# A change to a kernel

A Trainium2 kernel in raw Bass. Each change is traced through the code before it is run; then its result is given, and at the end why.

## The inputs

The reference program's inputs, by name, type and shape:

~~~text
x: float32 [32, 64, 1024]
cond_128: float32 [32, 128]
L0_cond_W0: float32 [128, 128]
L0_cond_b0: float32 [128]
L0_cond_W1: float32 [128, 128]
L0_cond_b1: float32 [128]
L0_cond_W2: float32 [128, 8]
L0_cond_b2: float32 [8]
L0_cond_weight: float32 [8, 64, 64, 1]
L0_cond_bias_k: float32 [8, 64]
L0_ffn_W_base: float32 [1024, 1024]
L0_ffn_gate_W: float32 [8, 1024]
L0_ffn_A: float32 [8, 8, 1024]
L0_ffn_B: float32 [8, 1024, 8]
~~~

## The kernel

This version passes the check below. Parts that the changes do not touch are left out, as marked.

~~~python
import concourse.bass as bass
from concourse import mybir
from contextlib import ExitStack
F32 = mybir.dt.float32
F32R = mybir.dt.float32r
U32 = mybir.dt.uint32
I32 = mybir.dt.int32
ACT = mybir.ActivationFunctionType
ALU = mybir.AluOpType
AX = mybir.AxisListType
P = 128
BATCH, CH, D = 32, 64, 1024
TOK = BATCH * CH
TILES = TOK // P
PAIRS = TILES // 2
KC = D // P
K = 8
E, R = 8, 8
ER = E * R
SCALING = 2.0
HID = 128
GZ = E + ER
OG = P // K // 2
NG = CH // OG
REP = P // K
AGG_BANK = 2
GS = 160
NAT = 4
G = 3
WIDTH = [364, 366, 366]
FIRST = [0, 364, 730]
NCOL = GZ + D
assert sum(WIDTH) == NCOL
SKIP = [GZ, 0, 0]
OUT0 = [0, WIDTH[0] - GZ, WIDTH[0] - GZ + WIDTH[1]]
OUTN = [WIDTH[0] - GZ, WIDTH[1], WIDTH[2]]
C_EMB, C_W0, C_W1, C_W2 = 0, 32, 160, 288
C_B0, C_B1, C_B2 = 296, 297, 298
C_MLP = 306
C_BK = 306
C_WL = C_BK + P
C_ALL = C_WL + NG * P
PC = 2
PIECES = G * KC // PC
PER_G = KC // PC
def build(nc, x, xt, wext, wn, bt, small, out):
    x_t = x.rearrange("b c h -> (b c) h").rearrange("(t p) h -> t p h", p=P)
    out_t = out.rearrange("b c h -> (b c) h").rearrange("(t p) h -> t p h", p=P)
    with ExitStack() as ctx:
        def sb(name, shape, dt=F32):
            return ctx.enter_context(nc.sbuf_tensor(name, shape, dt))
        def ps(name):
            return ctx.enter_context(nc.psum_tensor(name, [P, 512], F32))
        def sem(name):
            return ctx.enter_context(nc.semaphore(name))
# ... lines 56 to 62 left out
        w_sum = sb("w_sum", [P, NCOL])
        b_hi = sb("b_hi", [P, D], F32R)
        b_lo = sb("b_lo", [P, D], F32R)
        xt_raw = sb("xt_raw", [P, 2, D])
        xt_hi = sb("xt_hi", [P, 2, D], F32R)
        xt_lo = sb("xt_lo", [P, 2, D], F32R)
        x_nat = sb("x_nat", [P, 2, D])
# ... lines 70 to 75 left out
        bias = sb("bias", [P, TILES])
# ... lines 77 to 90 left out
        ident = sb("ident", [P, P])
# ... lines 92 to 101 left out
        weight = sb("weight", [P, 2])
        gate_a = sb("gate_a", [P, E])
        gate = sb("gate", [P, E])
        lora = sb("lora", [P, ER])
        lora_split = sb("lora_split", [P, 2, ER], F32R)
        lora_t = sb("lora_t", [P, P], F32R)
        z_ps = [ps(f"z_ps{g}") for g in range(G)]
        o_ps = [ps(f"o_ps{g}") for g in range(G)]
        t_ps = ps("t_ps")
        s_ps = ps("s_ps")
        mlp_loaded = sem("mlp_loaded")
        par_loaded = sem("par_loaded")
        bt_loaded = sem("bt_loaded")
# ... lines 115 to 117 left out
        xn_loaded = [sem("xn_loaded_even"), sem("xn_loaded_odd")]
        w_loaded = [sem(f"w_loaded{n}") for n in range(PIECES)]
        out_stored = [sem("out_stored_even"), sem("out_stored_odd")]
        consts = sem("consts")
# ... lines 122 to 124 left out
        expert_ready = sem("expert_ready")
# ... lines 126 to 137 left out
        w_hi_ready = sem("w_hi_ready")
        w_lo_ready = sem("w_lo_ready")
        g_part_ready = sem("g_part_ready")
        g_sum_mm = sem("g_sum_mm")
        g_sum_ready = sem("g_sum_ready")
        late_biased = sem("late_biased")
        wn_loaded = [sem(f"wn_loaded{n}") for n in range(NAT)]
        r_step = sem("r_step")
        diag_step = sem("diag_step")
        sum_mm = sem("sum_mm")
        sum_ready = sem("sum_ready")
        b_hi_ready = sem("b_hi_ready")
        b_lo_ready = sem("b_lo_ready")
        x_hi_ready = sem("x_hi_ready")
        x_lo_ready = sem("x_lo_ready")
        x0_hi_ready = sem("x0_hi_ready")
        x1_hi_ready = sem("x1_hi_ready")
        x01_lo_ready = sem("x01_lo_ready")
        x_biased = sem("x_biased")
        z_done = sem("z_done")
        z_hi_ready = sem("z_hi_ready")
        z_lo_ready = sem("z_lo_ready")
        blk_hi_ready = sem("blk_hi_ready")
        blk_lo_ready = sem("blk_lo_ready")
        o_done = sem("o_done")
        gate_step = sem("gate_step")
        ratio_ready = sem("ratio_ready")
        lora_t_mm = sem("lora_t_mm")
        lora_t_ready = sem("lora_t_ready")
        main_done = sem("main_done")
        evacuated = sem("evacuated")
        GATE_STEPS = 13
        Z_FIRST = [(0, 0), (1, 0), (0, 1), (0, 2), (1, 1), (1, 2)]
        agg_banks = [o_ps[1], o_ps[2], t_ps, z_ps[2]]
        def w_cols(w, g, k):
            at = KC * FIRST[g] + k * WIDTH[g]
            return w[:, at:at + WIDTH[g]]
        def piece(w, n):
            g, q = n // PER_G, n % PER_G
            at = KC * FIRST[g] + q * PC * WIDTH[g]
            return w[:, at:at + PC * WIDTH[g]]
        def x_half(half):
            return slice(half * D // 2, (half + 1) * D // 2)
        def z_at(t, g):
            return o_ps[0] if isinstance(t, int) and (t, g) == (0, 0) else z_ps[g]
        def z_place(t, g):
            if isinstance(t, int) and (t, g) in Z_FIRST:
                return Z_FIRST.index((t, g)) + 1
            return G * t + g + 1
        def z_cols(z, g):
            return z[:, FIRST[g]:FIRST[g] + WIDTH[g]]
        block = ctx.enter_context(nc.Block())
        @block.sync
        def _(sp):
            def load_xt(t, parity):
                sp.dma_start(xt_raw[:, parity, :], xt[t]).then_inc(xt_loaded[parity], 16)
            def load_xn(t, parity):
                sp.dma_start(x_nat[:, parity, :], x_t[t]).then_inc(xn_loaded[parity], 16)
            sp.dma_start(par[:, 0:C_MLP], small[:, 0:C_MLP]).then_inc(mlp_loaded, 16)
            def load_x01(t, half):
                cols = x_half(half)
                sp.dma_start(xt_raw[:, t, cols], xt[t][:, cols]).then_inc((x0_loaded, x1_loaded)[t][half], 16)
            def load_w(n):
                sp.dma_start(piece(w_raw, n), piece(wext, n)).then_inc(w_loaded[n], 16)
# ... lines 202 to 208 left out
            load_w(3)
            sp.dma_start(par[:, C_MLP:C_ALL], small[:, C_MLP:C_ALL]).then_inc(par_loaded, 16)
            for n in range(PER_G, PIECES):
                load_w(n)
            for half in range(2):
                sp.dma_start(out_sb[half * ER:(half + 1) * ER, 0, :], bt).then_inc(bt_loaded, 16)
            sp.wait_ge(x01_lo_ready, 3)
            load_xt(2, 0)
            load_xn(0, 0)
            load_xn(1, 1)
            def load_wn(n):
                sp.dma_start(w_nat[:, n % NAT, :], wn[n * P:(n + 1) * P, :]).then_inc(wn_loaded[n % NAT], 16)
            for n in range(NAT):
                load_wn(n)
            sp.wait_ge(x01_lo_ready, 4)
            load_xt(3, 1)
            for n in range(NAT, KC):
                sp.wait_ge(r_step, n - NAT + 1)
                load_wn(n)
            def step(j, parity, load_t=True, load=True, keep=False):
                t = 2 * j + parity
                if load_t:
                    sp.wait_ge(x_lo_ready, t - 2)
                    load_xt(t + 1, 1 - parity)
                sp.wait_ge(evacuated, G * t)
                if not keep:
                    sp.dma_start(out_t[t - 1], out_sb[:, 1 - parity, :]).then_inc(out_stored[1 - parity], 16)
                if load:
                    load_xn(t + 1, 1 - parity)
            step(0, 1, load_t=False, keep=True)
            step(1, 0, load_t=False, keep=True)
            sp.wait_ge(x_lo_ready, 1)
            load_xt(4, 0)
            for t in range(2):
# ... lines 243 to 257 left out
        def _(pool):
            nc.gpsimd.memset(ones[:, :], 1.0).then_inc(consts, 1)
            nc.gpsimd.memset(ones_r[:, :].bitcast(F32), 1.0).then_inc(ones_ready, 1)
            nc.gpsimd.memset(ident32[:, :], 0.0).then_inc(consts, 1)
            nc.gpsimd.memset(group_mask[:, :], 1.0).then_inc(consts, 1)
            nc.gpsimd.memset(ident[:, :], 0.0).then_inc(consts, 1)
            nc.gpsimd.memset(ones_32[:, :], 1.0).then_inc(ones32_ready, 1)
            nc.gpsimd.memset(blk_hi[:, :, :].bitcast(U32), 0).then_inc(zeros_ready, 1)
            nc.gpsimd.memset(blk_lo[:, :, :].bitcast(U32), 0).then_inc(zeros_ready, 1)
            pool.wait_ge(consts, 4)
            nc.gpsimd.affine_select(out=ident32[:, :], in_=ident32[:, :], compare_op=ALU.not_equal, fill=1.0,
                                    base=0, pattern=[[-1, BATCH]], channel_multiplier=1).then_inc(consts, 1)
            nc.gpsimd.affine_select(out=group_mask[:, :], in_=group_mask[:, :], compare_op=ALU.is_ge, fill=0.0,
                                    base=0, pattern=[[-K, REP]], channel_multiplier=1).then_inc(consts, 1)
            pool.wait_ge(consts, 6)
            nc.gpsimd.affine_select(out=group_mask[:, :], in_=group_mask[:, :], compare_op=ALU.is_ge, fill=0.0,
                                    base=K - 1, pattern=[[K, REP]], channel_multiplier=-1).then_inc(consts, 1)
            nc.gpsimd.affine_select(out=ident[:, :], in_=ident[:, :], compare_op=ALU.not_equal, fill=1.0,
                                    base=0, pattern=[[-1, P]], channel_multiplier=1).then_inc(consts, 1)
            nc.gpsimd.iota(expert_i[:, :], pattern=[[1, E]], base=0, channel_multiplier=0).then_inc(consts, 1)
            pool.wait_ge(consts, 9)
            nc.gpsimd.tensor_copy(expert_no[:, :], expert_i[:, :]).then_inc(expert_ready, 1)
            def x_low(t, parity):
                pool.wait_ge(x_hi_ready, t)
                nc.gpsimd.tensor_tensor(xt_lo[:, parity, :], xt_raw[:, parity, :],
                                        xt_hi[:, parity, :].bitcast(F32), ALU.subtract).then_inc(x_lo_ready, 1)
            def diagonal(n):
                pool.wait_ge(r_step, n + 1)
                nc.gpsimd.tensor_scalar(r_diag[:, n, :], ident[:, :], r_col[:, n:n + 1], None,
                                        ALU.mult).then_inc(diag_step, 1)
            pool.wait_ge(consts, 8)
            for n in range(4):
                diagonal(n)
            x_low(2, 0)
            for n in range(4, KC):
                diagonal(n)
            x_low(3, 1)
            with pool.Fori(2, PAIRS) as j:
                x_low(2 * j, 0)
                x_low(2 * j + 1, 1)
        @block.scalar
        def _(act):
            def x1_high(half):
                cols = x_half(half)
                act.wait_ge(x1_loaded[half], 16)
                nc.scalar.activation(xt_hi[:, 1, cols], xt_raw[:, 1, cols],
                                     ACT.Copy).then_inc((x1_hi_ready, x_hi_ready)[half], 1)
            def x_high(j, parity, first=False):
                t = 2 * j + parity
                act.wait_ge(xt_loaded[parity], j * 16)
                act.wait_ge(z_done, z_place(0, G - 1) if first else G * (t - 1))
                nc.scalar.activation(xt_hi[:, parity, :], xt_raw[:, parity, :], ACT.Copy).then_inc(x_hi_ready, 1)
            def w_high(n):
                act.wait_ge(w_loaded[n], 16)
                nc.scalar.activation(piece(w_hi, n), piece(w_raw, n), ACT.Copy).then_inc(w_hi_ready, 1)
            def z_high(t, g, first=False):
                act.wait_ge(z_done, z_place(t, g))
                if not first:
                    act.wait_ge(o_done, G * (t - 1) + g + 1)
                nc.scalar.activation(z_cols(z_hi, g), z_at(t, g)[:, 0:WIDTH[g]], ACT.Copy).then_inc(z_hi_ready, 1)
            def block_high(t, parity, first=False):
                if not first:
                    act.wait_ge(o_done, G * (t - 1))
                for s in range(2):
                    rows = slice(CH * s, CH * (s + 1))
                    nc.scalar.activation(blk_hi[rows, parity, rows],
                                         agg[rows, bass.ds(t, 1), :].rearrange("p t c -> p (t c)"),
                                         ACT.Copy).then_inc(blk_hi_ready, 1)
            def row_sum(n):
                act.wait_ge(wn_loaded[n % NAT], 16 * (n // NAT + 1))
                nc.scalar.activation(w_nat[:, n % NAT, :], w_nat[:, n % NAT, :], ACT.Copy,
                                     accum_out=r_col[:, n:n + 1]).then_inc(r_step, 1)
            def sum_copy(h):
                act.wait_ge(sum_mm, h + 1)
                cols = x_half(h)
                nc.scalar.activation(w_sum[:, GZ + cols.start:GZ + cols.stop], s_ps[:, :],
                                     ACT.Copy).then_inc(sum_ready, 1)
            def step(j, parity, last=False, sums=False):
                t = 2 * j + parity
                z_high(t - 1, 2)
                act.wait_ge(lora_t_mm, t)
                nc.scalar.activation(lora_t[:, :], t_ps[:, 0:P], ACT.Copy).then_inc(lora_t_ready, 1)
                if sums:
                    sum_copy(0)
                if not last:
                    x_high(j + parity, 1 - parity)
                z_high(t, 0)
                block_high(t, parity)
                if last:
                    ratio_exp(t)
                    z_high(t, 1)
                else:
                    z_high(t, 1)
                    ratio_exp(t)
            def ratio_exp(t):
                act.wait_ge(gate_step, GATE_STEPS * t + 3)
                nc.scalar.activation(ratio[:, 0:1], top[:, 0:1], ACT.Exp, bias=top[:, 1:2],
                                     scale=-1.0).then_inc(ratio_ready, 1)
# ... lines 356 to 372 left out
            for g in range(NG // AGG_BANK):
                act.wait_ge(agg_mm, g + 1)
                n = AGG_BANK * OG
                src = agg_banks[g][:, 0:n * TILES].rearrange("p (o t) -> p t o", o=n)
                nc.scalar.activation(agg[:, :, n * g:n * (g + 1)], src, ACT.Copy).then_inc(agg_ready, 1)
            act.wait_ge(zeros_ready, 2)
            act.wait_ge(agg_ready, NG // AGG_BANK)
            block_high(0, 0, first=True)
            for n in range(2 * PER_G + 1, PIECES):
                w_high(n)
            z_high(0, 1, first=True)
            act.wait_ge(g_sum_mm, 1)
            nc.scalar.activation(w_sum[:, 0:GZ], s_ps[:, GS:GS + GZ], ACT.Copy).then_inc(g_sum_ready, 1)
            act.wait_ge(consts, 8)
            nc.scalar.activation(ident_r[:, :], ident[:, :], ACT.Copy).then_inc(ident_ready, 1)
            ratio_exp(0)
            act.wait_ge(bt_loaded, 32)
            nc.scalar.activation(b_hi[:, :], out_sb[:, 0, :], ACT.Copy).then_inc(b_hi_ready, 1)
            z_high(0, 2, first=True)
            x_high(1, 0, first=True)
            z_high(1, 0)
            row_sum(0)
            act.wait_ge(lora_t_mm, 1)
            nc.scalar.activation(lora_t[:, :], t_ps[:, 0:P], ACT.Copy).then_inc(lora_t_ready, 1)
            block_high(1, 1, first=True)
            row_sum(1)
            z_high(1, 1)
            row_sum(2)
            row_sum(3)
            ratio_exp(1)
# ... lines 403 to 408 left out
            step(1, 1)
            with act.Fori(2, PAIRS - 1) as j:
                step(j, 0)
                step(j, 1)
            step(PAIRS - 1, 0)
            step(PAIRS - 1, 1, last=True)
            act.wait_ge(lora_t_mm, TILES)
            nc.scalar.activation(lora_t[:, :], t_ps[:, 0:P], ACT.Copy).then_inc(lora_t_ready, 1)
            z_high(TILES - 1, 2)
        @block.vector
        def _(dve):
            def x_low(t, half):
                cols = x_half(half)
                nc.vector.tensor_tensor(xt_lo[:, t, cols], xt_raw[:, t, cols],
                                        xt_hi[:, t, cols].bitcast(F32), ALU.subtract).then_inc(x01_lo_ready, 1)
            def w_low(n):
                dve.wait_ge(w0_hi_ready if n == 0 else w_hi_ready, max(n, 1))
                nc.vector.tensor_tensor(piece(w_lo, n), piece(w_raw, n), piece(w_hi, n).bitcast(F32),
                                        ALU.subtract).then_inc(w_lo_ready, 1)
            def z_low(t, g):
                dve.wait_ge(z_hi_ready, G * t + g + 1)
                nc.vector.tensor_tensor(z_cols(z_lo, g), z_at(t, g)[:, 0:WIDTH[g]], z_cols(z_hi, g).bitcast(F32),
                                        ALU.subtract).then_inc(z_lo_ready, 1)
            def block_low(t, parity):
                dve.wait_ge(blk_hi_ready, 2 * t + 2)
                for s in range(2):
                    rows = slice(CH * s, CH * (s + 1))
                    nc.vector.tensor_tensor(blk_lo[rows, parity, rows],
                                            agg[rows, bass.ds(t, 1), :].rearrange("p t c -> p (t c)"),
                                            blk_hi[rows, parity, rows].bitcast(F32),
                                            ALU.subtract).then_inc(blk_lo_ready, 1)
            def x_bias(j, parity, cols=slice(0, D)):
                t = 2 * j + parity
                dve.wait_ge(xn_loaded[parity], (j + 1) * 16)
                nc.vector.scalar_tensor_tensor(x_nat[:, parity, cols], w_sum[:, GZ + cols.start:GZ + cols.stop],
                                               bias[:, bass.ds(t, 1)], x_nat[:, parity, cols],
                                               ALU.mult, ALU.add).then_inc(x_biased, 1)
            def gating(t):
                base = GATE_STEPS * t
                dve.wait_ge(o_done, G * t + 1)
                nc.vector.scalar_tensor_tensor(logits[:, :], w_sum[:, 0:E], bias[:, bass.ds(t, 1)],
                                               o_ps[0][:, 0:E], ALU.mult, ALU.add).then_inc(gate_step, 1)
                dve.wait_ge(gate_step, base + 1)
                nc.vector.scalar_tensor_tensor(z_a[:, :], w_sum[:, E:GZ], bias[:, bass.ds(t, 1)],
                                               o_ps[0][:, E:GZ], ALU.mult, ALU.add).then_inc(gate_step, 1)
                nc.vector.max(top[:, :], logits[:, :]).then_inc(gate_step, 1)
                dve.wait_ge(ratio_ready, t + 1)
                nc.vector.tensor_scalar(denom[:, :], ratio[:, :], 1.0, 1.0 / SCALING,
                                        ALU.add, ALU.mult).then_inc(gate_step, 1)
                nc.vector.max_index(top_at[:, :], top[:, :], logits[:, :]).then_inc(gate_step, 1)
                dve.wait_ge(gate_step, base + 4)
                nc.vector.reciprocal(weight[:, 0:1], denom[:, :]).then_inc(gate_step, 1)
                dve.wait_ge(gate_step, base + 5)
                nc.vector.tensor_tensor(onehot[:, :, :], expert_no[:, None, :].to_broadcast([P, 2, E]),
                                        top_at[:, 0:2, None].to_broadcast([P, 2, E]),
                                        ALU.is_equal).then_inc(gate_step, 1)
                dve.wait_ge(gate_step, base + 6)
                nc.vector.tensor_tensor(weight[:, 1:2], weight[:, 0:1], ratio[:, :],
                                        ALU.mult).then_inc(gate_step, 1)
                dve.wait_ge(gate_step, base + 7)
                nc.vector.tensor_scalar(gate_a[:, :], onehot[:, 0, :], weight[:, 0:1], None,
                                        ALU.mult).then_inc(gate_step, 1)
                dve.wait_ge(gate_step, base + 9)
                nc.vector.scalar_tensor_tensor(gate[:, :], onehot[:, 1, :], weight[:, 1:2], gate_a[:, :],
                                               ALU.mult, ALU.add).then_inc(gate_step, 1)
                dve.wait_ge(gate_step, base + 10)
                nc.vector.tensor_tensor(lora[:, :].rearrange("p (e r) -> p e r", r=R),
                                        z_a[:, :].rearrange("p (e r) -> p e r", r=R),
                                        gate[:, :, None].to_broadcast([P, E, R]),
                                        ALU.mult).then_inc(gate_step, 1)
                dve.wait_ge(gate_step, base + 11)
                nc.vector.tensor_copy(lora_split[:, 0, :], lora[:, :]).then_inc(gate_step, 1)
                dve.wait_ge(gate_step, base + 12)
                nc.vector.tensor_tensor(lora_split[:, 1, :], lora[:, :], lora_split[:, 0, :].bitcast(F32),
                                        ALU.subtract).then_inc(gate_step, 1)
            def add_out(j, parity, first=False, groups=range(G), early=False):
                t = 2 * j + parity
                if early:
                    dve.wait_ge(xn_loaded[parity], 16)
                else:
                    dve.wait_ge(x_biased, t - 1)
                if not first:
                    dve.wait_ge(out_stored[parity], j * 16)
                for g in groups:
                    cols = slice(OUT0[g], OUT0[g] + OUTN[g])
                    dve.wait_ge(main_done, G * t + g + 1)
                    nc.vector.tensor_tensor(out_sb[:, parity, cols], o_ps[g][:, SKIP[g]:SKIP[g] + OUTN[g]],
                                            x_nat[:, parity, cols], ALU.add).then_inc(evacuated, 1)
            def late_bias(t):
                nc.vector.scalar_tensor_tensor(out_sb[:, t, :], w_sum[:, GZ:NCOL], bias[:, t:t + 1], out_sb[:, t, :],
                                               ALU.mult, ALU.add).then_inc(late_biased, 1)
            def step(j, parity, early=False, last=False):
                t = 2 * j + parity
                z_low(t - 1, 2)
                if not early:
                    x_bias(j, parity)
                z_low(t, 0)
                block_low(t, parity)
                add_out(j - 1 + parity, 1 - parity, first=early, early=early)
                if early:
                    z_low(t, 1)
                    gating(t)
                    dve.wait_ge(sum_ready, 2)
                    late_bias(0)
                    dve.wait_ge(evacuated, 2 * G)
                    late_bias(1)
                    x_bias(j, parity)
                elif last:
                    gating(t)
                    z_low(t, 1)
                else:
                    z_low(t, 1)
                    gating(t)
            def x0_high(half):
                cols = x_half(half)
                dve.wait_ge(x0_loaded[half], 16)
                nc.vector.tensor_copy(xt_hi[:, 0, cols], xt_raw[:, 0, cols]).then_inc(x0_hi_ready, 1)
                dve.wait_ge(x0_hi_ready, half + 1)
            x0_high(0)
            x_low(0, 0)
# ... lines 529 to 552 left out
            for s in range(2):
                rows = slice(CH * s, CH * (s + 1))
                att_s = att_t[rows, :].rearrange("p (t s) -> p t s", s=2)[:, :, s]
                nc.vector.tensor_tensor(att_diag[rows, :, :],
                                        group_mask[rows, OG * s:OG * (s + 1), None].to_broadcast([CH, OG, TILES]),
                                        att_s[:, None, :].to_broadcast([CH, OG, TILES]),
                                        ALU.mult).then_inc(diag_ready, 1)
            nc.vector.tensor_reduce(g_part[:, :],
                                    w_raw[:, 0:KC * WIDTH[0]].rearrange("p (k c) -> p c k", k=KC)[:, 0:GZ, :],
                                    AX.X, ALU.add).then_inc(g_part_ready, 1)
            for n in range(PER_G, 2 * PER_G):
                w_low(n)
            dve.wait_ge(bias_mm, 1)
            for s in range(2):
                rows = slice(CH * s, CH * (s + 1))
                src = s_ps[rows, 128:128 + BATCH].rearrange("p (t s) -> p t s", s=2)[:, :, s]
                nc.vector.tensor_copy(bias[rows, :], src).then_inc(bias_ready, 1)
            z_low(0, 0)
            w_low(2 * PER_G)
            block_low(0, 0)
            for n in range(2 * PER_G + 1, PIECES):
                w_low(n)
            z_low(0, 1)
            dve.wait_ge(expert_ready, 1)
            dve.wait_ge(bias_ready, 2)
            dve.wait_ge(g_sum_ready, 1)
            gating(0)
            dve.wait_ge(b_hi_ready, 1)
            nc.vector.tensor_tensor(b_lo[:, :], out_sb[:, 0, :], b_hi[:, :].bitcast(F32),
                                    ALU.subtract).then_inc(b_lo_ready, 1)
            def first_tile_out(g):
                cols = slice(OUT0[g], OUT0[g] + OUTN[g])
                dve.wait_ge(main_done, g + 1)
                nc.vector.tensor_tensor(out_sb[:, 0, cols], o_ps[g][:, SKIP[g]:SKIP[g] + OUTN[g]],
                                        x_nat[:, 0, cols], ALU.add).then_inc(evacuated, 1)
            z_low(0, 2)
            z_low(1, 0)
            block_low(1, 1)
            dve.wait_ge(xn_loaded[0], 16)
            first_tile_out(0)
            first_tile_out(1)
            z_low(1, 1)
            gating(1)
            first_tile_out(2)
            step(1, 0, early=True)
            step(1, 1)
            with dve.Fori(2, PAIRS - 1) as j:
                step(j, 0)
                step(j, 1)
            step(PAIRS - 1, 0)
            step(PAIRS - 1, 1, last=True)
            add_out(PAIRS - 1, 1, groups=range(1))
            z_low(TILES - 1, G - 1)
            add_out(PAIRS - 1, 1, groups=range(1, G - 1))
            cols = slice(OUT0[G - 1], D)
            dve.wait_ge(o_done, G * TILES)
            nc.vector.tensor_tensor(out_sb[:, 1, cols], o_ps[G - 1][:, 0:WIDTH[G - 1]], x_nat[:, 1, cols],
                                    ALU.add).then_inc(evacuated, 1)
        @block.tensor
        def _(pe):
            def z_group(t, parity, g, chunks=range(KC), by_piece=False, bank_free=False):
                if not bank_free:
                    pe.wait_ge(z_lo_ready, G * (t - 1) + g + 1)
                for k in chunks:
                    if by_piece and k % PC == 0:
                        pe.wait_ge(w_lo_ready, PER_G * g + k // PC + 1)
                    hi = xt_hi[:, parity, k * P:(k + 1) * P]
                    lo = xt_lo[:, parity, k * P:(k + 1) * P]
                    dst = z_at(t, g)[:, 0:WIDTH[g]]
                    nc.tensor.matmul(dst, hi, w_cols(w_hi, g, k), start=(k == 0), stop=False)
                    nc.tensor.matmul(dst, hi, w_cols(w_lo, g, k), start=False, stop=False)
                    last = nc.tensor.matmul(dst, lo, w_cols(w_hi, g, k), start=False, stop=(k == KC - 1))
                if k == KC - 1:
                    last.then_inc(z_done, 1)
            def o_group(t, parity, g, bank_free=False, start=True):
                pe.wait_ge(z_hi_ready, G * t + g + 1)
                if g == 0:
                    pe.wait_ge(blk_lo_ready, 2 * (t + 1))
                if not bank_free:
                    pe.wait_ge(evacuated, G * (t - 1) + g + 1)
                dst = o_ps[g][:, 0:WIDTH[g]]
                nc.tensor.matmul(dst, blk_hi[:, parity, :], z_cols(z_hi, g), start=start, stop=False,
                                 skip_group_check=True)
                nc.tensor.matmul(dst, blk_lo[:, parity, :], z_cols(z_hi, g), start=False, stop=False,
                                 skip_group_check=True)
                pe.wait_ge(z_lo_ready, G * t + g + 1)
                nc.tensor.matmul(dst, blk_hi[:, parity, :], z_cols(z_lo, g), start=False, stop=not start,
                                 skip_group_check=True).then_inc(o_done, 1)
            def lora_groups(t, groups=range(G)):
                pe.wait_ge(lora_t_ready, t + 1)
                for g in groups:
                    cols = slice(OUT0[g], OUT0[g] + OUTN[g])
                    dst = o_ps[g][:, SKIP[g]:SKIP[g] + OUTN[g]]
                    nc.tensor.matmul(dst, lora_t[:, :], b_hi[:, cols], start=False, stop=False,
                                     skip_group_check=True)
                    nc.tensor.matmul(dst, lora_t[:, :], b_lo[:, cols], start=False, stop=True,
                                     skip_group_check=True).then_inc(main_done, 1)
            def transpose_lora(t):
                pe.wait_ge(gate_step, GATE_STEPS * (t + 1))
                nc.tensor.matmul(t_ps[:, 0:P], lora_split[:, :, :].rearrange("p a c -> p (a c)"), ident_r[:, :],
                                 start=True, stop=True).then_inc(lora_t_mm, 1)
            def row_sums(h):
                if h > 0:
                    pe.wait_ge(sum_ready, h)
                pe.wait_ge(diag_step, 4 * (h + 1))
                nc.tensor.matmul(s_ps[:, :], ones_32[:, :],
                                 r_diag[:, 4 * h:4 * (h + 1), :].rearrange("p n c -> p (n c)"),
                                 start=True, stop=True).then_inc(sum_mm, 1)
            def step(j, parity, sums=False):
                t = 2 * j + parity
                pe.wait_ge(x_lo_ready, t - 1)
                if sums:
                    z_group(t, parity, 0, chunks=range(PC))
                    transpose_lora(t - 1)
                    z_group(t, parity, 0, chunks=range(PC, KC), bank_free=True)
                else:
                    z_group(t, parity, 0)
                o_group(t - 1, 1 - parity, 2)
                lora_groups(t - 1)
                z_group(t, parity, 1)
                o_group(t, parity, 0)
                z_group(t, parity, 2)
                if sums:
                    row_sums(1)
                o_group(t, parity, 1)
                transpose_lora(t)
            def warm(n):
                for _ in range(n):
                    nc.tensor.matmul(t_ps[:, :], ones_r[:, :], ones_r[:, None, :].to_broadcast([P, 4, P]),
                                     start=True, stop=True)
# ... lines 683 to 699 left out
            def first_z(t, q):
                pe.wait_ge(x01_lo_ready, 1 + t + 2 * (q // 2))
                z_group(t, t, 0, chunks=range(PC * q, PC * (q + 1)), by_piece=True, bank_free=True)
# ... lines 703 to 723 left out
                                      att_diag[:, :, :].rearrange("p o t -> p (o t)"), start=True, stop=True)
                if g % AGG_BANK == AGG_BANK - 1:
                    mm.then_inc(agg_mm, 1)
            z_group(0, 0, 1, by_piece=True, bank_free=True)
            pe.wait_ge(bias_ready, 2)
            pe.wait_ge(ones32_ready, 1)
            pe.wait_ge(g_part_ready, 1)
            nc.tensor.matmul(s_ps[:, GS:GS + GZ], ones_32[:, :], g_part[:, :], start=True, stop=True).then_inc(g_sum_mm, 1)
            pe.wait_ge(agg_ready, NG // AGG_BANK)
            pe.wait_ge(z_lo_ready, 1)
            o_group(0, 0, 0, bank_free=True)
            z_group(0, 0, 2, by_piece=True, bank_free=True)
            o_group(0, 0, 1, bank_free=True)
            z_group(1, 1, 1, chunks=range(KC - 2))
            pe.wait_ge(ident_ready, 1)
            transpose_lora(0)
            z_group(1, 1, 1, chunks=range(KC - 2, KC), bank_free=True)
            o_group(0, 0, 2, bank_free=True)
            pe.wait_ge(b_lo_ready, 1)
            lora_groups(0)
            z_group(1, 1, 2, chunks=range(PC))
            o_group(1, 1, 0)
            z_group(1, 1, 2, chunks=range(PC, KC), bank_free=True)
            o_group(1, 1, 1)
            pe.wait_ge(g_sum_ready, 1)
            row_sums(0)
            step(1, 0, sums=True)
            step(1, 1)
            with pe.Fori(2, PAIRS - 1) as j:
                step(j, 0)
                step(j, 1)
            step(PAIRS - 1, 0)
            t = TILES - 1
            pe.wait_ge(x_lo_ready, t - 1)
            z_group(t, 1, 0)
            o_group(t - 1, 0, 2)
# ... lines 760 to 764 left out
            o_group(t, 1, 1)
            transpose_lora(t)
            z_group(t, 1, 2, chunks=range(KC // 2, KC), bank_free=True)
            lora_groups(t, groups=range(G - 1))
            pe.wait_ge(evacuated, G * t)
            dst = o_ps[G - 1][:, 0:WIDTH[G - 1]]
            nc.tensor.matmul(dst, lora_t[:, :], b_hi[:, OUT0[G - 1]:D], start=True, stop=False,
                             skip_group_check=True)
            nc.tensor.matmul(dst, lora_t[:, :], b_lo[:, OUT0[G - 1]:D], start=False, stop=False,
                             skip_group_check=True)
            o_group(t, 1, G - 1, start=False)
def kernel(**inputs):
    import numpy as np
    import concourse.bacc as bacc
    from concourse import mybir as mb
    from concourse.bass_utils import run_bass_kernel_spmd
    a = {k: np.asarray(v) for k, v in inputs.items()}
    wt = np.concatenate([a["L0_ffn_gate_W"], a["L0_ffn_A"].reshape(ER, D), a["L0_ffn_W_base"]], axis=0).T
    wt = wt.reshape(KC, P, NCOL).transpose(1, 0, 2)
    wext = np.concatenate([wt[:, :, f:f + n].reshape(P, KC * n) for f, n in zip(FIRST, WIDTH)], axis=1)
    bt = a["L0_ffn_B"].transpose(0, 2, 1).reshape(ER, D)
    small = np.zeros((P, C_ALL), np.float32)
    small[:, C_EMB:C_EMB + BATCH] = a["cond_128"].T
    small[:, C_W0:C_W0 + HID] = a["L0_cond_W0"]
    small[:, C_W1:C_W1 + HID] = a["L0_cond_W1"]
    small[:, C_W2:C_W2 + K] = a["L0_cond_W2"]
    small[:, C_B0] = a["L0_cond_b0"]
    small[:, C_B1] = a["L0_cond_b1"]
    small[0, C_B2:C_B2 + K] = a["L0_cond_b2"]
    for s in range(2):
        small[0:K, C_BK + CH * s:C_BK + CH * (s + 1)] = a["L0_cond_bias_k"]
    wl = a["L0_cond_weight"].reshape(K, NG, OG, CH).transpose(2, 0, 1, 3).reshape(CH, NG, CH)
    for s in range(2):
        view = small[CH * s:CH * (s + 1), C_WL:C_ALL]
        for g in range(NG):
            view[:, P * g + CH * s:P * g + CH * (s + 1)] = wl[:, g]
    xt = a["x"].reshape(TILES, P, KC, P).transpose(0, 3, 2, 1).reshape(TILES, P, D)
    nc = bacc.Bacc("TRN2", target_bir_lowering=False, num_devices=1)
    arrays = {"x_in": a["x"], "xt_in": xt, "wext_in": wext, "wn_in": a["L0_ffn_W_base"], "bt_in": bt, "small_in": small}
    arrays = {k: np.ascontiguousarray(v) for k, v in arrays.items()}
    aps = [nc.dram_tensor(k, v.shape, mb.dt.from_np(v.dtype), kind="ExternalInput").ap() for k, v in arrays.items()]
    out = nc.dram_tensor("out_0", (BATCH, CH, D), mb.dt.float32, kind="ExternalOutput").ap()
    build(nc, *aps, out)
    r = run_bass_kernel_spmd(nc, [arrays], core_ids=[0])
    return r.results[0]["out_0"]
~~~

## The check

Each version is built for the chip and then run in the instruction-level simulator with its race detector on. The run must end, and the outputs must be finite and agree with the reference within bounds. A version can fail by a data race, a semaphore race, a deadlock, NaN or inf, wrong values, a read of memory that it has not written, or a refusal by the build. The simulator fills memory that was never written with NaN and refuses most reads of bytes that still belong to an earlier tile.

## Change 1, to the kernel above

~~~diff
--- before.py
+++ after.py
@@ -25,7 +25,9 @@
 REP = P // K
 AGG_BANK = 2
 GS = 160
-NAT = 4
+TS = 256
+ROW_HI, ROW_LO = 64, 96
+NAT = 3
 G = 3
 WIDTH = [364, 366, 366]
 FIRST = [0, 364, 730]
@@ -105,6 +107,10 @@
         lora = sb("lora", [P, ER])
         lora_split = sb("lora_split", [P, 2, ER], F32R)
         lora_t = sb("lora_t", [P, P], F32R)
+        lora_b = sb("lora_b", [P, P], F32R)
+        bias_row = sb("bias_row", [P, TILES, P])
+        bias_t_hi = sb("bias_t_hi", [TILES, P], F32R)
+        bias_t_lo = sb("bias_t_lo", [TILES, P], F32R)
         z_ps = [ps(f"z_ps{g}") for g in range(G)]
         o_ps = [ps(f"o_ps{g}") for g in range(G)]
         t_ps = ps("t_ps")
@@ -141,6 +147,13 @@
         g_sum_mm = sem("g_sum_mm")
         g_sum_ready = sem("g_sum_ready")
         late_biased = sem("late_biased")
+        bias_t_mm = sem("bias_t_mm")
+        bias_t_hi_ready = sem("bias_t_hi_ready")
+        bias_t_lo_ready = sem("bias_t_lo_ready")
+        row_zeroed = sem("row_zeroed")
+        row_loaded = sem("row_loaded")
+        row_hi_ready = sem("row_hi_ready")
+        row_lo_ready = sem("row_lo_ready")
         wn_loaded = [sem(f"wn_loaded{n}") for n in range(NAT)]
         r_step = sem("r_step")
         diag_step = sem("diag_step")
@@ -153,7 +166,6 @@
         x0_hi_ready = sem("x0_hi_ready")
         x1_hi_ready = sem("x1_hi_ready")
         x01_lo_ready = sem("x01_lo_ready")
-        x_biased = sem("x_biased")
         z_done = sem("z_done")
         z_hi_ready = sem("z_hi_ready")
         z_lo_ready = sem("z_lo_ready")
@@ -222,6 +234,14 @@
                 load_wn(n)
             sp.wait_ge(x01_lo_ready, 4)
             load_xt(3, 1)
+            sp.wait_ge(row_zeroed, 1)
+            sp.wait_ge(bias_t_hi_ready, 1)
+            for row in (ROW_HI, ROW_LO):
+                sp.dma_start(bias_row[row:row + 1, :, :],
+                             bias_t_hi[:, :].bitcast(F32)).then_inc(row_loaded, 16)
+            sp.wait_ge(bias_t_lo_ready, 1)
+            sp.dma_start(bias_row[ROW_HI + 1:ROW_HI + 2, :, :],
+                         bias_t_lo[:, :].bitcast(F32)).then_inc(row_loaded, 16)
             for n in range(NAT, KC):
                 sp.wait_ge(r_step, n - NAT + 1)
                 load_wn(n)
@@ -277,24 +297,16 @@
             nc.gpsimd.iota(expert_i[:, :], pattern=[[1, E]], base=0, channel_multiplier=0).then_inc(consts, 1)
             pool.wait_ge(consts, 9)
             nc.gpsimd.tensor_copy(expert_no[:, :], expert_i[:, :]).then_inc(expert_ready, 1)
-            def x_low(t, parity):
-                pool.wait_ge(x_hi_ready, t)
-                nc.gpsimd.tensor_tensor(xt_lo[:, parity, :], xt_raw[:, parity, :],
-                                        xt_hi[:, parity, :].bitcast(F32), ALU.subtract).then_inc(x_lo_ready, 1)
             def diagonal(n):
                 pool.wait_ge(r_step, n + 1)
                 nc.gpsimd.tensor_scalar(r_diag[:, n, :], ident[:, :], r_col[:, n:n + 1], None,
                                         ALU.mult).then_inc(diag_step, 1)
             pool.wait_ge(consts, 8)
-            for n in range(4):
+            pool.wait_ge(expert_ready, 1)
+            nc.gpsimd.memset(bias_row[ROW_HI:P, :, :], 0.0).then_inc(row_zeroed, 1)
+            pool.wait_ge(row_zeroed, 1)
+            for n in range(KC):
                 diagonal(n)
-            x_low(2, 0)
-            for n in range(4, KC):
-                diagonal(n)
-            x_low(3, 1)
-            with pool.Fori(2, PAIRS) as j:
-                x_low(2 * j, 0)
-                x_low(2 * j + 1, 1)
         @block.scalar
         def _(act):
             def x1_high(half):
@@ -329,14 +341,27 @@
                                      accum_out=r_col[:, n:n + 1]).then_inc(r_step, 1)
             def sum_copy(h):
                 act.wait_ge(sum_mm, h + 1)
+                act.wait_ge(b_lo_ready, 1)
                 cols = x_half(h)
+                nc.scalar.activation(b_lo[ROW_LO:ROW_LO + 1, cols], s_ps[ROW_LO:ROW_LO + 1, :],
+                                     ACT.Copy).then_inc(row_hi_ready, 1)
+                nc.scalar.activation(b_lo[ROW_HI:ROW_HI + 2, cols], s_ps[ROW_HI:ROW_HI + 2, :],
+                                     ACT.Copy).then_inc(row_hi_ready, 1)
                 nc.scalar.activation(w_sum[:, GZ + cols.start:GZ + cols.stop], s_ps[:, :],
                                      ACT.Copy).then_inc(sum_ready, 1)
+            def lora_copy(t, biased=True):
+                act.wait_ge(lora_t_mm, t + 1)
+                nc.scalar.activation(lora_t[:, :], t_ps[:, 0:P], ACT.Copy).then_inc(lora_t_ready, 1)
+                nc.scalar.activation(lora_b[0:ER, :], t_ps[0:ER, 0:P], ACT.Copy).then_inc(lora_t_ready, 1)
+                if biased:
+                    act.wait_ge(row_loaded, 48)
+                    nc.scalar.activation(lora_b[ROW_HI:P, :],
+                                         bias_row[ROW_HI:P, bass.ds(t, 1), :].rearrange("p t c -> p (t c)"),
+                                         ACT.Copy).then_inc(lora_t_ready, 1)
             def step(j, parity, last=False, sums=False):
                 t = 2 * j + parity
                 z_high(t - 1, 2)
-                act.wait_ge(lora_t_mm, t)
-                nc.scalar.activation(lora_t[:, :], t_ps[:, 0:P], ACT.Copy).then_inc(lora_t_ready, 1)
+                lora_copy(t - 1, biased=not sums)
                 if sums:
                     sum_copy(0)
                 if not last:
@@ -382,6 +407,8 @@
                 w_high(n)
             z_high(0, 1, first=True)
             act.wait_ge(g_sum_mm, 1)
+            act.wait_ge(bias_t_mm, 1)
+            nc.scalar.activation(bias_t_hi[:, :], s_ps[0:TILES, TS:TS + P], ACT.Copy).then_inc(bias_t_hi_ready, 1)
             nc.scalar.activation(w_sum[:, 0:GZ], s_ps[:, GS:GS + GZ], ACT.Copy).then_inc(g_sum_ready, 1)
             act.wait_ge(consts, 8)
             nc.scalar.activation(ident_r[:, :], ident[:, :], ACT.Copy).then_inc(ident_ready, 1)
@@ -392,8 +419,7 @@
             x_high(1, 0, first=True)
             z_high(1, 0)
             row_sum(0)
-            act.wait_ge(lora_t_mm, 1)
-            nc.scalar.activation(lora_t[:, :], t_ps[:, 0:P], ACT.Copy).then_inc(lora_t_ready, 1)
+            lora_copy(0, biased=False)
             block_high(1, 1, first=True)
             row_sum(1)
             z_high(1, 1)
@@ -412,8 +438,7 @@
                 step(j, 1)
             step(PAIRS - 1, 0)
             step(PAIRS - 1, 1, last=True)
-            act.wait_ge(lora_t_mm, TILES)
-            nc.scalar.activation(lora_t[:, :], t_ps[:, 0:P], ACT.Copy).then_inc(lora_t_ready, 1)
+            lora_copy(TILES - 1)
             z_high(TILES - 1, 2)
         @block.vector
         def _(dve):
@@ -437,12 +462,17 @@
                                             agg[rows, bass.ds(t, 1), :].rearrange("p t c -> p (t c)"),
                                             blk_hi[rows, parity, rows].bitcast(F32),
                                             ALU.subtract).then_inc(blk_lo_ready, 1)
-            def x_bias(j, parity, cols=slice(0, D)):
-                t = 2 * j + parity
-                dve.wait_ge(xn_loaded[parity], (j + 1) * 16)
-                nc.vector.scalar_tensor_tensor(x_nat[:, parity, cols], w_sum[:, GZ + cols.start:GZ + cols.stop],
-                                               bias[:, bass.ds(t, 1)], x_nat[:, parity, cols],
-                                               ALU.mult, ALU.add).then_inc(x_biased, 1)
+            def x_low_next(t, parity):
+                dve.wait_ge(x_hi_ready, t)
+                nc.vector.tensor_tensor(xt_lo[:, parity, :], xt_raw[:, parity, :],
+                                        xt_hi[:, parity, :].bitcast(F32), ALU.subtract).then_inc(x_lo_ready, 1)
+            def row_low(h):
+                cols = x_half(h)
+                dve.wait_ge(row_hi_ready, 2 * h + 1)
+                dve.wait_ge(sum_ready, h + 1)
+                nc.vector.tensor_tensor(b_lo[ROW_LO:ROW_LO + 1, cols], s_ps[ROW_LO:ROW_LO + 1, :],
+                                        b_lo[ROW_LO:ROW_LO + 1, cols].bitcast(F32),
+                                        ALU.subtract).then_inc(row_lo_ready, 1)
             def gating(t):
                 base = GATE_STEPS * t
                 dve.wait_ge(o_done, G * t + 1)
@@ -481,12 +511,9 @@
                 dve.wait_ge(gate_step, base + 12)
                 nc.vector.tensor_tensor(lora_split[:, 1, :], lora[:, :], lora_split[:, 0, :].bitcast(F32),
                                         ALU.subtract).then_inc(gate_step, 1)
-            def add_out(j, parity, first=False, groups=range(G), early=False):
+            def add_out(j, parity, first=False, groups=range(G)):
                 t = 2 * j + parity
-                if early:
-                    dve.wait_ge(xn_loaded[parity], 16)
-                else:
-                    dve.wait_ge(x_biased, t - 1)
+                dve.wait_ge(xn_loaded[parity], (j + 1) * 16)
                 if not first:
                     dve.wait_ge(out_stored[parity], j * 16)
                 for g in groups:
@@ -497,28 +524,28 @@
             def late_bias(t):
                 nc.vector.scalar_tensor_tensor(out_sb[:, t, :], w_sum[:, GZ:NCOL], bias[:, t:t + 1], out_sb[:, t, :],
                                                ALU.mult, ALU.add).then_inc(late_biased, 1)
-            def step(j, parity, early=False, last=False):
+            def step(j, parity, early=False, late=False, last=False):
                 t = 2 * j + parity
                 z_low(t - 1, 2)
-                if not early:
-                    x_bias(j, parity)
-                z_low(t, 0)
-                block_low(t, parity)
-                add_out(j - 1 + parity, 1 - parity, first=early, early=early)
-                if early:
-                    z_low(t, 1)
-                    gating(t)
+                if late:
+                    row_low(1)
                     dve.wait_ge(sum_ready, 2)
                     late_bias(0)
                     dve.wait_ge(evacuated, 2 * G)
                     late_bias(1)
-                    x_bias(j, parity)
-                elif last:
+                if not last:
+                    x_low_next(t + 1, 1 - parity)
+                z_low(t, 0)
+                block_low(t, parity)
+                add_out(j - 1 + parity, 1 - parity, first=early)
+                if last:
                     gating(t)
                     z_low(t, 1)
                 else:
                     z_low(t, 1)
                     gating(t)
+                if early:
+                    row_low(0)
             def x0_high(half):
                 cols = x_half(half)
                 dve.wait_ge(x0_loaded[half], 16)
@@ -573,6 +600,10 @@
             for n in range(2 * PER_G + 1, PIECES):
                 w_low(n)
             z_low(0, 1)
+            dve.wait_ge(bias_t_hi_ready, 1)
+            dve.wait_ge(g_sum_ready, 1)
+            nc.vector.tensor_tensor(bias_t_lo[:, :], s_ps[0:TILES, TS:TS + P], bias_t_hi[:, :].bitcast(F32),
+                                    ALU.subtract).then_inc(bias_t_lo_ready, 1)
             dve.wait_ge(expert_ready, 1)
             dve.wait_ge(bias_ready, 2)
             dve.wait_ge(g_sum_ready, 1)
@@ -588,6 +619,7 @@
             z_low(0, 2)
             z_low(1, 0)
             block_low(1, 1)
+            x_low_next(2, 0)
             dve.wait_ge(xn_loaded[0], 16)
             first_tile_out(0)
             first_tile_out(1)
@@ -595,7 +627,7 @@
             gating(1)
             first_tile_out(2)
             step(1, 0, early=True)
-            step(1, 1)
+            step(1, 1, late=True)
             with dve.Fori(2, PAIRS - 1) as j:
                 step(j, 0)
                 step(j, 1)
@@ -638,15 +670,17 @@
                 pe.wait_ge(z_lo_ready, G * t + g + 1)
                 nc.tensor.matmul(dst, blk_hi[:, parity, :], z_cols(z_lo, g), start=False, stop=not start,
                                  skip_group_check=True).then_inc(o_done, 1)
-            def lora_groups(t, groups=range(G)):
-                pe.wait_ge(lora_t_ready, t + 1)
+            def lora_pair(dst, cols, biased, start=False):
+                rows = slice(0, P if biased else ER)
+                nc.tensor.matmul(dst, lora_t[:, :], b_hi[:, cols], start=start, stop=False, skip_group_check=True)
+                return nc.tensor.matmul(dst, lora_b[rows, :], b_lo[rows, cols], start=False, stop=not start,
+                                        skip_group_check=True)
+            def lora_groups(t, groups=range(G), copies=None):
+                pe.wait_ge(lora_t_ready, copies or 3 * t + 1)
                 for g in groups:
                     cols = slice(OUT0[g], OUT0[g] + OUTN[g])
                     dst = o_ps[g][:, SKIP[g]:SKIP[g] + OUTN[g]]
-                    nc.tensor.matmul(dst, lora_t[:, :], b_hi[:, cols], start=False, stop=False,
-                                     skip_group_check=True)
-                    nc.tensor.matmul(dst, lora_t[:, :], b_lo[:, cols], start=False, stop=True,
-                                     skip_group_check=True).then_inc(main_done, 1)
+                    lora_pair(dst, cols, copies is None).then_inc(main_done, 1)
             def transpose_lora(t):
                 pe.wait_ge(gate_step, GATE_STEPS * (t + 1))
                 nc.tensor.matmul(t_ps[:, 0:P], lora_split[:, :, :].rearrange("p a c -> p (a c)"), ident_r[:, :],
@@ -654,11 +688,12 @@
             def row_sums(h):
                 if h > 0:
                     pe.wait_ge(sum_ready, h)
+                    pe.wait_ge(row_lo_ready, h)
                 pe.wait_ge(diag_step, 4 * (h + 1))
                 nc.tensor.matmul(s_ps[:, :], ones_32[:, :],
                                  r_diag[:, 4 * h:4 * (h + 1), :].rearrange("p n c -> p (n c)"),
                                  start=True, stop=True).then_inc(sum_mm, 1)
-            def step(j, parity, sums=False):
+            def step(j, parity, sums=False, late=False):
                 t = 2 * j + parity
                 pe.wait_ge(x_lo_ready, t - 1)
                 if sums:
@@ -668,7 +703,10 @@
                 else:
                     z_group(t, parity, 0)
                 o_group(t - 1, 1 - parity, 2)
-                lora_groups(t - 1)
+                if late:
+                    pe.wait_ge(row_lo_ready, 2)
+                    pe.wait_ge(row_hi_ready, 4)
+                lora_groups(t - 1, copies=4 if sums else None)
                 z_group(t, parity, 1)
                 o_group(t, parity, 0)
                 z_group(t, parity, 2)
@@ -727,6 +765,8 @@
             z_group(0, 0, 1, by_piece=True, bank_free=True)
             pe.wait_ge(bias_ready, 2)
             pe.wait_ge(ones32_ready, 1)
+            pe.wait_ge(consts, 8)
+            nc.tensor.matmul(s_ps[0:TILES, TS:TS + P], bias[:, :], ident[:, :], start=True, stop=True).then_inc(bias_t_mm, 1)
             pe.wait_ge(g_part_ready, 1)
             nc.tensor.matmul(s_ps[:, GS:GS + GZ], ones_32[:, :], g_part[:, :], start=True, stop=True).then_inc(g_sum_mm, 1)
             pe.wait_ge(agg_ready, NG // AGG_BANK)
@@ -740,15 +780,16 @@
             z_group(1, 1, 1, chunks=range(KC - 2, KC), bank_free=True)
             o_group(0, 0, 2, bank_free=True)
             pe.wait_ge(b_lo_ready, 1)
-            lora_groups(0)
+            lora_groups(0, copies=2)
             z_group(1, 1, 2, chunks=range(PC))
             o_group(1, 1, 0)
             z_group(1, 1, 2, chunks=range(PC, KC), bank_free=True)
             o_group(1, 1, 1)
             pe.wait_ge(g_sum_ready, 1)
+            pe.wait_ge(bias_t_lo_ready, 1)
             row_sums(0)
             step(1, 0, sums=True)
-            step(1, 1)
+            step(1, 1, late=True)
             with pe.Fori(2, PAIRS - 1) as j:
                 step(j, 0)
                 step(j, 1)
@@ -768,10 +809,7 @@
             lora_groups(t, groups=range(G - 1))
             pe.wait_ge(evacuated, G * t)
             dst = o_ps[G - 1][:, 0:WIDTH[G - 1]]
-            nc.tensor.matmul(dst, lora_t[:, :], b_hi[:, OUT0[G - 1]:D], start=True, stop=False,
-                             skip_group_check=True)
-            nc.tensor.matmul(dst, lora_t[:, :], b_lo[:, OUT0[G - 1]:D], start=False, stop=False,
-                             skip_group_check=True)
+            lora_pair(dst, slice(OUT0[G - 1], D), True, start=True)
             o_group(t, 1, G - 1, start=False)
 def kernel(**inputs):
     import numpy as np
~~~

### Trace

1. Hunks in order.
- Constants: TS=256, ROW_HI=64, ROW_LO=96, NAT 4→3 (w_nat slots, wn_loaded).
- New SBUF: lora_b, bias_row [128,16,128] F32, bias_t_hi/lo [16,128] F32R.
- Seven new semaphores; x_biased goes.
- SP: three DMAs bias_t_hi/lo → bias_row rows 64, 96, 65, on row_loaded.
- Pool: x_low removed; memset of bias_row[64:128]; diagonals 0..7 in one run.
- ACT sum_copy: writes b_lo rows 96 and 64:66 from s_ps; lora_copy writes lora_t, lora_b, 2 or 3 increments.
- ACT prologue: bias_t_hi from s_ps[0:16, 256:384].
- DVE: x_bias replaced by x_low_next and row_low; add_out waits xn_loaded; late_bias moves to step(1,1); bias_t_lo added; x_low_next(2,0).
- PE: lora_pair; new lora_t_ready thresholds; row_sums waits row_lo_ready; bias transpose into s_ps; bias_t_lo_ready before row_sums(0).

2. Space. SBUF grows 8192+512+512+512 = 9728 B per partition; NAT=3 returns 4096 B if w_nat is sized by NAT. Those declarations are left out, so no total can be formed. PSUM stays at 8 banks.

3. Operands. Engine operands start at partitions 0, 64 or 96. row_low and bias_t_lo have one PSUM input each, and both inputs share a start partition. The memset covers [64:128] of an F32 tensor. The DMAs use `.bitcast(F32)`, so no cast occurs on the SP queue; source 16×128, destination 1×16×128 elements, 2048 each. The bias matmul is [128,16]ᵀ·[128,128] → [16,128] in columns 256:384, clear of GS 160:232 and 128:160.

4. Values. out_sb rows 0:64 and 64:128 both hold bt, and lora_t rows 0:64 are hi, rows 64:128 lo. First matmul: (hi+lo)·b_hi. Second: rows 0:64 hi·b_lo; row 64 bias_hi·sum_hi; row 65 bias_lo·sum_hi; row 96 bias_hi·sum_lo; the other lora_b rows are memset zeros against finite b_lo. Only lo·lo terms drop. Tiles 0 and 1 use rows 0:64 and keep late_bias; tiles 2..15 get the bias here. lora_b[64:128] is first written in lora_copy(2), before the first biased read.

5. lora_t_ready counts. Copies give 2 (t=0), 4 (t=1), 7 (t=2), 10 (t=3), 46 (t=15). PE waits 2, 4, then 3t+1 = 7, 10, 46. Each threshold is the end of a whole lora_copy. PE cannot issue the next transpose before passing it, so no later increment can fill the count.

6. Is the rewrite of lora_b ordered after PE's previous read? lora_copy(t) waits lora_t_mm ≥ t+1. In the steady state transpose_lora(t) follows lora_groups(t-1) on PE, and the Trainium skill (PSUM — Partial Sum Buffer) states that matmuls start and complete in program order. transpose_lora(1) in the sums step comes after lora_groups(0). This holds on every trip.

7. s_ps, first use. ACT waits `g_sum_mm` 1 and `bias_t_mm` 1, reads both regions, increments g_sum_ready last. DVE's bias_t_lo waits bias_t_hi_ready and g_sum_ready, so ACT and DVE do not overlap in the bank. row_sums(0) overwrites the bank only after `pe.wait_ge(bias_t_lo_ready, 1)`. The transpose itself follows `bias_ready` 2, the end of DVE's earlier s_ps reads.

8. s_ps, row sums. sum_copy(0) reads after sum_mm 1; row_low(0) reads after sum_ready 1; row_sums(1) waits sum_ready 1 and row_lo_ready 1. The call to sum_copy(1) lies in lines left out. row_low(1) waits row_hi_ready 3 and sum_ready 2, and nothing writes s_ps afterwards.

9. b_lo rows 64, 65, 96. DVE writes all of b_lo; ACT waits b_lo_ready 1 before overwriting. Can PE be reading those rows? Unbiased pairs read `b_lo[0:ER]` only. The first biased read is behind `row_lo_ready` 2 and `row_hi_ready` 4. Is `row_hi_ready ≥ 1` ambiguous? Both increments come from ACT, and the accompanying sum_ready wait follows both in ACT's FIFO. Closed by ACT's own order: the first increment is the write of row 96, the row that row_low reads.

10. bias_row. Memset → row_zeroed → SP wait → three DMAs to distinct rows → `row_loaded` 48, the full count. ACT reads only after that; nothing rewrites bias_t_hi/lo.

11. Removed Pool x_low; its wait `x_hi_ready ≥ t` moves unchanged to DVE. x_lo_ready becomes 1 at t=2, t-1 at tile t, 14 at t=15; PE waits t-1, SP waits t-2. step(7,0) produces tile 15, the last step skips. The overwrite of xt_lo[parity] follows x_high's `z_done ≥ G*(t-1)`. For tile 2, z_place(0,2)=4 covers all tile-0 groups. x_hi_ready reaches 2 at x_high(1,0), given x1_high(1) gives 1.

12. Removed x_bias. add_out of tile t waits xn_loaded[parity] ≥ (j+1)·16: tile 1 → 16 odd; tile 2 → 32 even; tile 15 → 128 odd. load_xn(t+1) is issued after `evacuated ≥ G*t`, so tile t-1's reads of that slot are finished and only one load per semaphore is in flight.

13. Deadlock with NAT=3? SP: wn3 after r_step 1, wn4 after 2, up to wn7 after 5, all behind bias_t_lo_ready. That needs DVE past z_low(0,1), which needs from SP only loads issued earlier. No cycle.

14. Deadlock in the DVE order? x_low_next(2,0) sits after block_low(1,1). block_high(1,1) needs lora_t_mm 1, reached without x_lo_ready. x_low_next(3) in DVE step(1,0) needs x_high(tile 3), behind z_done 6, sum_copy(0), lora_copy(1), all from PE work before z_group(2,0) finishes; z_low(1,2) precedes it. row_low(0) follows gating(2), which needs o_group(2,0), ahead of row_sums(1) on PE. row_low(1) follows z_low(2,2) and needs row_sums(1), which needs only row_low(0). PE's late wait comes after that. Steady state: x_high(t+1) needs z_done G·t and lora_t_mm t, both produced before PE needs z_low(t,0). Placement of row_sum(4..7) is in lines left out.

15. late_bias moved. late_bias(0) follows row_low(1) and precedes add_out of tile 2, which waits out_stored[0] ≥ 16. That store needs late_biased (SP lines left out) and load_xn(2), load_xt(4) come earlier on SP: evacuated 3, 6 and x_lo_ready 1 are met in DVE step(1,0) or before. SP then stores and DVE proceeds. load_xt(5) waits behind the stores, needed only for x_high(tile 5), which is later. late_bias(1) keeps `evacuated ≥ 2G`; late_bias(0) is covered since main_done/PE waits on evacuated 3 precede sum_mm 2 through o_group(1,·,2).

16. Weighing. No certain fault appears in the printed lines. The riskiest new access is the overwrite of b_lo rows 64, 65, 96 and their biased read, closed by `act.wait_ge(b_lo_ready, 1)` and PE's `row_lo_ready` 2 / `row_hi_ready` 4. Residual risks are SBUF space, the partition-folding DMA at build, and same-engine reuse of lora_b. The forecast is a pass.

Verdict before the run: it passes the check (chance of passing: 62 in 100).

### Result

The version passed the check. It also gave the right result on a Trainium2 chip.

## Why change 1 passed

A near version failed with a data race:

~~~text
PsumBankConflict: PSUM bank conflict (core 0): DVE READ(s_ps) and the earlier Activation READ(s_ps) both use PSUM bank 7, partitions 0-31, and nothing orders them: the earlier instruction is Activation instruction #26 and engine DVE is only synchronized with Activation instructions through #25.
Prior Instruction I-271 : ACT Activation out=[dt.float32@w_sum_set:[[1096, 128], [1, 72]]] in=[dt.float32@s_ps_set+160:[[512, 128], [1, 72]], 0, 1, 0] func=ActivationFunctionType.Copy  update:S[g_sum_ready]++1
[cut]
~~~

From that version to this one:

~~~diff
--- before.py
+++ after.py
@@ -470,4 +470,5 @@
                 cols = x_half(h)
                 dve.wait_ge(row_hi_ready, 2 * h + 1)
+                dve.wait_ge(sum_ready, h + 1)
                 nc.vector.tensor_tensor(b_lo[ROW_LO:ROW_LO + 1, cols], s_ps[ROW_LO:ROW_LO + 1, :],
                                         b_lo[ROW_LO:ROW_LO + 1, cols].bitcast(F32),
@@ -601,4 +602,5 @@
             z_low(0, 1)
             dve.wait_ge(bias_t_hi_ready, 1)
+            dve.wait_ge(g_sum_ready, 1)
             nc.vector.tensor_tensor(bias_t_lo[:, :], s_ps[0:TILES, TS:TS + P], bias_t_hi[:, :].bitcast(F32),
                                     ALU.subtract).then_inc(bias_t_lo_ready, 1)
~~~

The weakest place is `s_ps`, one PSUM bank that the change gives two new DVE readers beside ACT's. The rule comes from the Trainium skill (PSUM — Partial Sum Buffer): two engines on one bank × quadrant collide, reads against reads and disjoint columns included.

In the prologue ACT reads `s_ps[0:TILES, TS:TS + P]` (increments `bias_t_hi_ready`), then `s_ps[:, GS:GS + GZ]` on all 128 partitions (increments `g_sum_ready`). DVE's `bias_t_lo` read covers partitions 0 to 15, columns 256:384. The near version waited only on `bias_t_hi_ready`, which matches the message: DVE is synchronized through Activation #25, while #26 is I-271, the copy into `w_sum` from offset 160, 72 columns, updating `g_sum_ready`. The DVE instruction is cut from the message, but the code fixes it: the `bias_t_lo` subtract is the near version's only DVE read of `s_ps` between the wait on `bias_t_hi_ready` and the later wait on `g_sum_ready`. The added `dve.wait_ge(g_sum_ready, 1)` orders it. Before the change that wait already stood ahead of `gating(0)`, and DVE's earlier `s_ps` reads were held apart by `pe.wait_ge(bias_ready, 2)`.

The other added line does the same in `row_low`. Its read at partition 96 shares a quadrant with the whole-bank `w_sum` copy that ends `sum_copy`, and `dve.wait_ge(sum_ready, h + 1)` puts it after that copy. Removing that wait alone: not run.

The trace in hindsight. The forecast was right. Step 7 decided it by naming the `g_sum_ready` wait that keeps ACT and DVE apart in the bank; step 8 did the same with `sum_ready` for `row_low`. Step 14 is false in saying that `row_sums(1)` "needs only row_low(0)": it also waits on `sum_ready` 1 and on `diag_step` 8, which needs `row_sum(4)` to `row_sum(7)` on ACT. Steps 2, 8, 11, 14 and 15 rested on left-out lines. The result settles the SBUF space, the partition-folding DMA and the reuse of `lora_b`. Step 16 ranked `b_lo` riskiest, but the near version broke on `s_ps`.

To carry over. When a change adds an ACT or DVE reader of a PSUM bank that the other engine also reads, check that its wait covers, directly or through another engine's wait, the other engine's last earlier access to that bank and quadrant, not only the instruction that produced its SBUF input. Different columns and read-only access do not exempt it.
